# A change to a kernel

A Trainium2 kernel in Tile for eight cores. Each change is traced through the code before it is run; then its result is given, and at the end why.

## The inputs

From the reference program:

~~~python
kernel_name = 'mk_vit_tower_d1_tok_img1024_r4_765c38'
~~~

The reference program's inputs, by name, type and shape, before any split over the cores:

~~~text
x: bfloat16 [16, 3, 96, 96]
L0_tok_W: bfloat16 [256, 768]
L0_tok_b: bfloat16 [256]
L0_tok_class_token: bfloat16 [1, 1, 256]
L0_tok_pos_embedding: bfloat16 [1, 37, 256]
L0_attn_Wq: bfloat16 [256, 1024]
L0_attn_bq: bfloat16 [1024]
L0_attn_Wk: bfloat16 [256, 1024]
L0_attn_bk: bfloat16 [1024]
L0_attn_Wv: bfloat16 [256, 1024]
L0_attn_bv: bfloat16 [1024]
L0_attn_Wo: bfloat16 [1024, 256]
L0_attn_bo: bfloat16 [256]
L0_ffn_router_w: bfloat16 [256, 8]
L0_ffn_router_b: bfloat16 [8]
L0_ffn_w1: bfloat16 [8, 256, 1024]
L0_ffn_b1: bfloat16 [8, 1024]
L0_ffn_w2: bfloat16 [8, 1024, 256]
L0_ffn_b2: bfloat16 [8, 256]
~~~

## The kernel

This version passes the check below.

~~~python
from contextlib import ExitStack
import numpy as np
import ml_dtypes
import concourse.bass as bass
from concourse import mybir
from concourse.masks import make_identity
BF = mybir.dt.bfloat16
F32 = mybir.dt.float32
AF = mybir.ActivationFunctionType
ALU = mybir.AluOpType
AX = mybir.AxisListType
ET = mybir.EngineType
ALL = ("core_a", "core_b", "hbm")
GROUPS = [list(range(8))]
T = 74
N = 37
CAP = 93
BIG = 512.0
PW = (48, 56, 56, 56, 40)
PO = tuple(slice(sum(PW[:k]), sum(PW[:k + 1])) for k in range(len(PW)))
C_SEL, C_TRI, C_IOTA, C_NI = 0, 128, 202, 298
C_END = 384
BANK = {2: 2, 0: 3, 4: 4, 1: 5, 3: 6, 5: 7}
def input_shard_spec():
    return {
        "x": (ALL, None, None, None),
        "L0_ffn_w1": (ALL, None, None),
        "L0_ffn_b1": (ALL, None),
        "L0_ffn_w2": (ALL, None, None),
        "L0_ffn_b2": (ALL, None),
    }
def _consts():
    c = np.zeros((128, C_END), np.float32)
    for n in range(T):
        i = n % N
        c[i, C_SEL + n] = 1.0
        c[37 if i == 0 else 38, C_SEL + n] = 1.0
    a = np.arange(T)
    c[:T, C_TRI:C_TRI + T] = (a[:, None] < a[None, :]) - BIG * np.eye(T)
    c[:, C_IOTA:C_IOTA + CAP] = np.arange(CAP)[None, :]
    for j in range(N):
        c[j, C_NI + j] = -1.0
        c[64 + j, C_NI + N + j] = -1.0
    return c.astype(ml_dtypes.bfloat16)
def kernel(tc, ins, outs):
    nc = tc.nc
    ins = {k: v[tuple(slice(None) for _ in v.shape)] for k, v in ins.items()}
    out = outs[0][:, :, :]
    consts = nc.inline_tensor(_consts(), name="cst")
    with (
        tc.sbuf_pool(name="sb", bufs=1) as sb,
        tc.psum_pool(name="pp", bufs=1) as pp,
        nc.allow_low_precision(reason="bf16 operands"),
        tc.manual_schedule(engines={ET.PE, ET.Activation, ET.DVE, ET.Pool, ET.SP}),
    ):
        _body(tc, nc, ins, out, consts, sb, pp)
def _body(tc, nc, ins, out, consts, sb, pp):
    starters = {}
    keep = []
    def st(shape, dt, name):
        return sb.tile(shape, dt, name=name)
    def bank(slot, name, shape=(128, 512), dt=F32):
        keep.append(pp.tile(list(shape), dt, name=name, offset=2048 * BANK[slot], bufs=1))
        return keep[-1]
    def pair(slot, name):
        keep.append(pp.tile([128, 2, 512], F32, name=name, offset=2048 * BANK[slot], bufs=1))
        return keep[-1]
    def mm(o, lhsT, rhs, key):
        p0 = o.base_partition()
        q = tuple(range(p0 // 32, (p0 + o.shape[0] - 1) // 32 + 1))
        d = starters.setdefault(key if isinstance(key, str) else id(key), {})
        first = [x for x in q if x in d]
        assert len(first) in (0, len(q))
        nc.tensor.matmul(o, lhsT, rhs, start=not first, stop=True, skip_group_check=True)
        for x in q:
            d[x] = True
    xs = st([72, 768], BF, "xs")
    xr = st([72, 6, 128], BF, "xr")
    wn = st([128, 2, 768], BF, "wn")
    cst = st([128, C_END], BF, "cst")
    pb = st([128, 256], BF, "pb")
    wq = st([128, 2, 1024], BF, "wq")
    wk = st([128, 2, 1024], BF, "wk")
    wv = st([128, 2, 1024], BF, "wv")
    wo = st([128, 8, 256], BF, "wo")
    w1 = st([128, 2, 1024], BF, "w1")
    w2 = st([128, 8, 256], BF, "w2")
    rw = st([128, 2, 8], BF, "rw")
    bk = st([128, 128], BF, "bk")
    bv = st([128, 1024], BF, "bv")
    bq = st([128, 1024], BF, "bq")
    b1 = st([128, 1024], BF, "b1")
    bs = st([128, 512], BF, "bs")
    rb = st([T, 8], BF, "rb")
    bo, b2 = bs[:, 0:256], bs[:, 256:512]
    def kxm(nm):
        a = ins[nm] if "attn" in nm else ins[nm][0]
        return a.rearrange("(c p) d -> p c d", p=128)
    nc.scalar.preload_act_table_set("natural_log_exp_and_others")
    nc.vector.memset(pb[:], 0.0)
    nc.sync.dma_start(out=xs[:], in_=ins["x"].rearrange("b c (g p) w -> (b c g) (p w)", p=8))
    nc.scalar.dma_start(out=wn[:, 0], in_=ins["L0_tok_W"][0:128, :])
    nc.sync.dma_start(out=wn[:, 1], in_=ins["L0_tok_W"][128:256, :])
    nc.scalar.dma_start(out=cst[:], in_=consts[:, :])
    nc.scalar.dma_start(out=rw[:], in_=ins["L0_ffn_router_w"].rearrange("(c p) d -> p c d", p=128))
    wos = st([128, 256], BF, "wos")
    identt = st([128, 128], BF, "ident")
    make_identity(nc, identt[:])
    nc.gpsimd.dma_start(out=pb[37:38, :], in_=ins["L0_tok_class_token"][0])
    nc.gpsimd.dma_start(out=pb[38:39, :], in_=ins["L0_tok_b"].unsqueeze(0))
    ident = identt[:]
    sel = cst[:, C_SEL:C_SEL + T]
    tri = cst[0:T, C_TRI:C_TRI + T]
    iota = cst[:, C_IOTA:C_IOTA + CAP]
    negI = [cst[b * 64:b * 64 + N, C_NI + b * N:C_NI + b * N + N] for b in range(2)]
    iota2 = st([T, CAP, 2], BF, "iota2")
    hT = st([128, 8, 128], BF, "hT")
    ones = st([128, 256], BF, "ones")
    nc.vector.memset(ones[:], 1.0)
    stt = {}
    for tag in "ab":
        stt[tag] = st([T, 5, 3], F32, "stt" + tag)
        nc.vector.memset(stt[tag][:, 4, 0:2], 0.0)
        nc.vector.memset(stt[tag][:, 4, 2:3], 256e-5)
    pT = st([128, 6, T], BF, "pT")
    nc.vector.memset(pT[:].rearrange("p k (b t) -> p k b t", b=2)[:, :, :, 0:1], 0.0)
    xnT = st([128, 2, 128], BF, "xnT")
    nc.vector.memset(xnT[:, :, N:64], 0.0)
    nc.vector.memset(bv[:], 0.0)
    nc.vector.memset(bk[:], 0.0)
    nc.vector.memset(bq[:], 0.0)
    fours = st([128, 64], BF, "fours")
    nc.vector.memset(fours[:], BIG / 128)
    c256 = st([128, 128], BF, "c256")
    nc.vector.memset(c256[:], 1.0 / 256)
    nc.vector.memset(bs[:], 0.0)
    pid = nc.vector.partition_id()
    def half(w, nm, hf):
        nc.sync.dma_start(out=w[:, :, hf * 512:hf * 512 + 512], in_=kxm(nm)[:, :, hf * 512:hf * 512 + 512])
    nc.sync.dma_start(out=pb[0:37, :], in_=ins["L0_tok_pos_embedding"][0])
    half(wk, "L0_attn_Wk", 0)
    half(wq, "L0_attn_Wq", 0)
    nc.gpsimd.dma_start(out=bv[0:1, :], in_=ins["L0_attn_bv"].unsqueeze(0))
    nc.gpsimd.dma_start(out=bq[0:1, :], in_=ins["L0_attn_bq"].unsqueeze(0))
    pidp = nc.gpsimd.partition_id()
    nc.gpsimd.dma_start(out=wos[:], in_=ins["L0_attn_Wo"][bass.ds(pidp * 128, 128), :])
    nc.sync.dma_start(out=bo[0:1, :], in_=ins["L0_attn_bo"].unsqueeze(0))
    nc.sync.dma_start(out=b2[0:1, :], in_=ins["L0_ffn_b2"])
    half(wk, "L0_attn_Wk", 1)
    half(wq, "L0_attn_Wq", 1)
    half(wv, "L0_attn_Wv", 0)
    half(wv, "L0_attn_Wv", 1)
    for w, nm, ends in ((wo, "L0_attn_Wo", (4, 8)), (w1, "L0_ffn_w1", (1, 2)), (w2, "L0_ffn_w2", (2, 4, 6, 8))):
        for lo, hi in zip((0,) + ends, ends):
            nc.sync.dma_start(out=w[:, lo:hi], in_=kxm(nm)[:, lo:hi])
    nc.gpsimd.dma_start(out=rb[0:T, :], in_=ins["L0_ffn_router_b"].unsqueeze(0).to_broadcast([T, 8]))
    wall = st([128, 8, 16], BF, "wall")
    NP = len(PW)
    xall = st([T, 8, 256], BF, "xall")
    mall = st([T, 8, 8], BF, "mall")
    oall = [st([CAP, 8, PW[k]], BF, f"oall{k}") for k in range(NP)]
    fall = st([T, 8, 256], BF, "fall")
    cm = tc.collective(replica_groups=GROUPS, shared_outs=[wall[:], mall[:], xall[:], fall[:]] + [o[:] for o in oall], sems=4 + NP)
    cc = cm.__enter__()
    sw, s0, s1, s2 = cc.sems[0:4]
    so = cc.sems[4:]
    def warm(o, n, cols=256):
        for _ in range(n):
            nc.tensor.matmul(o[:, 0:cols], ones[:, 0:128], ones[:, 0:cols], start=True, stop=True, skip_group_check=True)
    hps = [pp.tile([128, 512], F32, name=f"h{q}", offset=2048 * q, bufs=1) for q in range(2)]
    hx = [hps[q][0:T, 0:128] for q in range(2)]
    cols = [slice(0, 128), slice(128, 256)]
    warm(bank(5, "w0"), 8)
    for q in range(2):
        warm(hps[q], 1, 128)
    xrv = xr[:].rearrange("r w (p q) -> r w p q", p=8)
    xv = xs[:].rearrange("r (p w q) -> r w p q", p=8, w=6)
    nc.scalar.copy(xrv[:, 4:6], xv[:, 4:6])
    nc.scalar.dma_start(out=bk[0:8, :], in_=ins["L0_attn_bk"].rearrange("(c p) -> c p", p=128))
    for k in range(2):
        nc.vector.tensor_copy(xrv[:, 2 * k:2 * k + 2], xv[:, 2 * k:2 * k + 2])
    wT = st([128, 6, 256], BF, "wT")
    def wtrans(dh, hk):
        t = [bank((2, 4, 0, 2)[2 * dh + hk], f"wa{dh}{hk}", (128, 3, 64), BF), bank((3, 5, 1, 3)[2 * dh + hk], f"wb{dh}{hk}", (128, 3, 64), BF)]
        for kt in range(3):
            for r in range(2):
                for c in range(2):
                    k0 = (hk * 3 + kt) * 128 + c * 64
                    nc.tensor.transpose(t[r][c * 64:c * 64 + 64, kt, :], wn[r * 64:r * 64 + 64, dh, k0:k0 + 64], ident[r * 64:r * 64 + 64, r * 64:r * 64 + 64])
        for r in range(2):
            d0 = dh * 128 + r * 64
            (nc.scalar.copy, nc.vector.tensor_copy)[r](wT[:, 3 * hk:3 * hk + 3, d0:d0 + 64], t[r][:])
    xT = [bank(q, f"xT{q}", (128, 3, 72), BF) for q in range(2)]
    for gw in range(6):
        nc.tensor.transpose(xT[gw // 3][:, gw % 3, :], xr[:, gw, :], ident[0:72, 0:72])
    for q in range(2):
        for b in range(2):
            for half in range(2):
                o = pT[:].rearrange("p (c hf) t -> p c hf t", hf=2)[:, :, half, b * N + 1:b * N + 37].rearrange("p c (g w) -> p c g w", w=6)[:, :, :, q * 3:q * 3 + 3]
                i = xT[q][:].rearrange("p w (b c g h) -> p b h c g w", b=2, c=3, h=2)[:, b, half]
                (nc.vector.tensor_copy, nc.scalar.copy)[q](o, i)
    for dh in range(2):
        for hk in range(2):
            wtrans(dh, hk)
        nc.vector.memset(b1[:, dh * 512:dh * 512 + 512], 0.0)
    for q in range(2):
        for kt in range(6):
            mm(hx[q], pT[:, kt, :], wT[:, kt, cols[q]], hps[q])
        mm(hx[q], sel, pb[:, cols[q]], hps[q])
    def stats(tag, lv, mv):
        rs = st([T, 1], F32, "rs" + tag)
        for q in range(2):
            nc.vector.bn_stats(stt[tag][:, 2 * q:2 * q + 2].rearrange("p g s -> p (g s)"), hx[q])
        nc.vector.bn_aggr(mv, stt[tag][:])
        nc.scalar.activation(lv, mv[:, 1:2], AF.Ln)
        if tag == "a":
            nc.scalar.copy(biasT[:], btb[:, 0:16])
        nc.scalar.activation(rs[:], lv, AF.Exp, scale=-0.5)
        return rs
    q_ps = [bank(2, "q0"), bank(4, "q1")]
    v_ps = [bank(3, "v0"), bank(5, "v1")]
    biasT = st([128, 16], F32, "biasT")
    rwf = st([128, 2, 8], F32, "rwf")
    xm = st([T, 256], BF, "xm")
    xn = st([T, 256], BF, "xn")
    for hf in range(2):
        mm(v_ps[hf][0:101, :], ones[:, 0:101], bv[:, hf * 512:hf * 512 + 512], v_ps[hf])
    btb = bank(0, "btb")
    mm(btb[:, 0:8], bk[:], ident[:, 0:8], btb)
    for q in range(2):
        mm(btb[:, 8:16], c256[:], rw[:, q, :], btb)
    for q in range(2):
        mm(q_ps[q][:, 296:424], wos[:, cols[q]], ident, q_ps[q])
    for hf in range(2):
        for c4 in range(4):
            c = hf * 4 + c4
            mm(q_ps[hf][:, c4 * T:c4 * T + T], bq[:, c * 128:c * 128 + 128], ones[:, 0:T], q_ps[hf])
    wh = st([128, 2, 128 + T], BF, "wh")
    hbT = wh[:, :, 128:128 + T]
    mv = st([T, 2], F32, "mva")[:]
    rs = stats("a", bank(1, "lva")[0:T, 0:1], mv)
    rwc = st([128, 2, 2, 8], BF, "rwc")
    nc.gpsimd.tensor_tensor(rwf[:], rw[:], biasT[:, 8:16].unsqueeze(1).to_broadcast([128, 2, 8]), op=ALU.subtract)
    nc.gpsimd.tensor_copy(rwc[:, :, 0], rwf[:])
    nc.gpsimd.tensor_tensor(rwc[:, :, 1], rwf[:], rwc[:, :, 0], op=ALU.subtract)
    nc.gpsimd.dma_start(out=b1[0:1, :], in_=ins["L0_ffn_b1"])
    for q in range(2):
        nc.vector.tensor_scalar(xm[:, cols[q]], hx[q], mv[:, 0:1], None, op0=ALU.subtract)
    nc.vector.tensor_scalar(xn[:, cols[0]], xm[:, cols[0]], rs[:], None, op0=ALU.mult)
    nc.vector.tensor_scalar(xn[:, cols[1]], xm[:, cols[1]], rs[:], None, op0=ALU.mult)
    xo = xnT[:].rearrange("p q (b t) -> p q b t", b=2)[:, :, :, 0:N]
    for q in range(2):
        mm(q_ps[q][:, 424:424 + T], xm[:, cols[q]], ident[0:T, 0:T], q_ps[q])
        mm(q_ps[q][:, 424:424 + T], bo[:, cols[q]], ones[:, 0:T], q_ps[q])
    for q in range(2):
        tpq = bank(q, f"tp{q}", (128, T), BF)
        nc.tensor.transpose(tpq[:], xn[:, cols[q]], ident[0:T, 0:T])
        i = tpq[:].rearrange("p (b t) -> p b t", b=2)
        if q == 0:
            nc.scalar.copy(xo[:, q], i)
        else:
            nc.vector.tensor_copy(xo[:, q], i)
    for q in range(2):
        mm(hx[q], ones[:, 0:T], bo[:, cols[q]], hps[q])
    for q in range(2):
        nc.scalar.copy(wh[:, q], q_ps[q][:, 296:424 + T])
    wr_ps = hps[1][:, 496:512]
    wrl = st([128, 16], F32, "wrl")
    wrf = st([128, 8], F32, "wrf")
    wr = st([128, 2, 8], BF, "wr")
    HC = 4 * N
    qT = [st([128, 4 * T + 32], BF, f"qT{hf}") for hf in range(2)]
    for hf in range(2):
        nc.vector.memset(qT[hf][:, 4 * T:], 0.0)
    kT = [st([128, 4 * T], BF, f"kT{hf}") for hf in range(2)]
    v = st([128, 1024], BF, "v")
    aT = st([128, 8, T], BF, "aT")
    MW = (64, 37)
    pt = {}
    k_ps = [None, None]
    def qk(hf, which, lo=0, hi=4):
        w = (wq, wk)[which]
        if which == 1 and lo == 0:
            k_ps[hf] = bank(hf, f"k{hf}")
        ps = (q_ps, k_ps)[which][hf]
        for q in range(2):
            for c4 in range(lo, hi):
                c = hf * 4 + c4
                mm(ps[:, c4 * T:c4 * T + T], w[:, q, c * 128:c * 128 + 128], xo[:, q], ps)
        s = slice(hf * 4 + lo, hf * 4 + hi)
        sT = slice(lo * T, hi * T)
        i = ps[:, lo * T:hi * T]
        if which == 0:
            nc.scalar.copy(qT[hf][:, sT], i)
        else:
            nc.vector.tensor_tensor(kT[hf][:, sT].rearrange("p (c t) -> p c t", t=T), i.rearrange("p (c t) -> p c t", t=T), biasT[:, s].unsqueeze(2).to_broadcast([128, hi - lo, T]), op=ALU.add)
    def vmm(hf, q, eng=None):
        ps = v_ps[hf]
        s = slice(hf * 512, hf * 512 + 512)
        mm(ps[0:101, :], xnT[:, q, 0:101], wv[:, q, s], ps)
        if eng:
            eng(v[0:101, s], ps[0:101, :])
    S_ps = {}
    def scores(hf):
        S = S_ps[hf] = pair((2, 4)[hf], f"s{hf}")
        for which in range(2):
            for c4 in range(4):
                for b in range(2):
                    for par in range(2):
                        r0 = par * 64
                        g = b if which else b ^ par
                        l, r = (kT[hf], qT[hf]) if which else (qT[hf], kT[hf])
                        t0 = c4 * T + b * N
                        mm(S[g * 64:g * 64 + MW[g], par, which * 256 + c4 * N:which * 256 + c4 * N + N], l[r0:r0 + 64, t0:t0 + MW[g]], r[r0:r0 + 64, t0:t0 + N], f"s{hf}{par}")
    ms = {}
    def rowmax(hf):
        m = ms[hf] = st([128, 2, 4], BF, f"m{hf}")
        nc.vector.tensor_reduce(m[0:101], S_ps[hf][0:101, :, 0:HC].rearrange("p a (c j) -> p a c j", j=N), axis=AX.X, op=ALU.max)
    pt = {}
    def probs(hf):
        S = S_ps[hf]
        for c4 in range(4):
            for b in range(2):
                for par in range(2):
                    g = b ^ par
                    mm(S[b * 64:b * 64 + MW[b], par, 256 + c4 * N:256 + c4 * N + N], ms[hf][g * 64:g * 64 + N, par, c4:c4 + 1].to_broadcast([N, MW[b]]), negI[g], f"s{hf}{par}")
        p = pt[hf] = st([128, 2, HC], BF, f"p{hf}")
        nc.scalar.activation(p[0:101], S[0:101, :, 256:256 + HC], AF.Exp)
    o_ps = {}
    l_ps = {}
    ld = {}
    rd = {}
    def sums(hf):
        if hf:
            ld[0] = pair(4, "l1")
            l = l_ps[1] = [ld[0][:, b, 0:HC] for b in range(2)]
        else:
            l = l_ps[0] = [h[:, 128:128 + HC] for h in hps]
        for par in range(2):
            for b in range(2):
                nc.tensor.matmul(l[b][par * 64:par * 64 + 64], ones[b * 64:b * 64 + N, 0:64], pt[hf][b * 64:b * 64 + N, par], start=hf == 1, stop=True, skip_group_check=True)
    def log0(b):
        nc.scalar.activation(l_ps[0][b], l_ps[0][b], AF.Ln)
    def recip0():
        rd[0] = st([128, 2, HC], F32, "rd0")
        for b in range(2):
            nc.scalar.activation(rd[0][:, b], l_ps[0][b], AF.Exp, scale=-1.0)
    halves = [slice(0, HC // 2), slice(HC // 2, HC)]
    def recip1():
        l = ld[0]
        d = [st([128, 2, HC // 2], F32, f"ld{k}")[:] for k in range(2)]
        rd[1] = st([128, 2, HC], F32, "rd1")
        for k in range(2):
            nc.scalar.activation(d[k], l[:, :, halves[k]], AF.Ln)
        for k in range(2):
            nc.scalar.activation(rd[1][:, :, halves[k]], d[k], AF.Exp, scale=-1.0)
    def values(hf):
        o = o_ps[hf] = pair((2, 3)[hf], f"o{hf}")
        for c4 in range(4):
            for b in range(2):
                for par in range(2):
                    hd = (hf * 4 + c4) * 2 + par
                    mm(o[par * 64:par * 64 + 64, b, c4 * N:c4 * N + N], v[b * 64:b * 64 + N, hd * 64:hd * 64 + 64], pt[hf][b * 64:b * 64 + N, par, c4 * N:c4 * N + N], f"o{hf}{b}")
    def norm(hf):
        for s in halves:
            c = slice(hf * 4 + s.start // N, hf * 4 + s.stop // N)
            nc.vector.tensor_tensor(aT[:, c, :].rearrange("p c (b i) -> p b c i", b=2), o_ps[hf][:, :, s].rearrange("p b (c i) -> p b c i", i=N), rd[hf][:, :, s].rearrange("p b (c i) -> p b c i", i=N), op=ALU.mult)
    def vcopy(hf, lo=0, hi=512):
        nc.vector.tensor_copy(v[0:101, hf * 512 + lo:hf * 512 + hi], v_ps[hf][0:101, lo:hi])
    qk(0, 1)
    qk(0, 0)
    qk(1, 1)
    qk(1, 0)
    for q in range(2):
        nc.tensor.matmul(wr_ps, wh[:, q, 0:128], rwc[:, q].rearrange("p k e -> p (k e)"), start=False, stop=True, skip_group_check=True)
    nc.scalar.copy(wrl[:], wr_ps)
    nc.gpsimd.tensor_tensor(wrf[:], wrl[:, 0:8], wrl[:, 8:16], op=ALU.add)
    nc.gpsimd.tensor_copy(wr[:, 0], wrf[:])
    nc.gpsimd.tensor_tensor(wr[:, 1], wrf[:], wr[:, 0], op=ALU.subtract)
    scores(0)
    rowmax(0)
    vmm(0, 0)
    scores(1)
    rowmax(1)
    for k in range(2):
        s = slice(8 * k, 8 * k + 8)
        cc.remote_dma_broadcast_einops(wall[:, :, s], wr[:].rearrange("p k e -> p (k e)")[:, s], remote_sem=sw, repeat="R p f -> S p R f")
    probs(0)
    vmm(0, 1)
    vcopy(0)
    vmm(1, 0)
    sums(0)
    log0(0)
    probs(1)
    vmm(1, 1)
    vcopy(1)
    log0(1)
    recip0()
    values(0)
    sums(1)
    recip1()
    norm(0)
    values(1)
    def wo_rows(*qc):
        for q, cs in qc:
            for c in cs:
                mm(hx[q], aT[:, c, :], wo[:, c, cols[q]], hps[q])
    lg = bank(4, "lg")
    def wo_lg(cs):
        for k in range(2):
            for c in cs:
                mm(lg[0:T, 0:8], aT[:, c, :], wall[:, c, k * 8:k * 8 + 8], lg)
    wo_rows((0, (0, 1)), (1, (0, 1)))
    wo_rows((0, (2, 3)), (1, (2, 3)))
    norm(1)
    nc.vector.tensor_copy(iota2[:], iota[0:T].unsqueeze(2).to_broadcast([T, CAP, 2]))
    wo_rows((0, (4, 5)), (1, (4,)))
    wo_rows((0, (6, 7)), (1, (5, 6, 7)))
    for q in range(2):
        for k in range(2):
            mm(lg[0:T, 0:8], hbT[:, q, :], rwc[:, q, k, :], lg)
    cc.wait_inc(sw, 32, acquire=[wall[:]])
    wo_lg(range(8))
    xm2 = st([T, 128], BF, "xm2")
    mv = st([T, 2], F32, "mvb")[:]
    rs = stats("b", bank(5, "lvb")[0:T, 0:1], mv)
    nc.vector.tensor_scalar(xm2[:], hx[0], mv[:, 0:1], None, op0=ALU.subtract)
    lgt = st([T, 8], F32, "lgt")
    nc.vector.scalar_tensor_tensor(lgt[:], lg[0:T, 0:8], rs[:], rb[:], op0=ALU.mult, op1=ALU.add)
    nmr = st([T, 1], F32, "nmr")
    nc.vector.tensor_scalar(nmr[:], mv[:, 0:1], rs[:], -1.0, op0=ALU.mult, op1=ALU.mult)
    warm(bank(0, "wx"), 4)
    xb = st([T, 256], BF, "xb")
    XC = 84
    xc = [slice(0, XC), slice(XC, 256)]
    nc.scalar.activation(xb[:, 0:XC], xm2[:, 0:XC], AF.Copy, scale=rs[:])
    nc.scalar.activation(xb[:, 128:256], hx[1], AF.Identity, scale=rs[:], bias=nmr[:])
    m8 = st([T, 8], F32, "m8")
    nc.vector.max(m8[:], lgt[:])
    mask = st([T, 8], BF, "mask")
    nc.vector.tensor_scalar(mask[:], lgt[:], m8[:, 1:2], None, op0=ALU.is_ge)
    nc.vector.tensor_scalar(xb[:, XC:128], xm2[:, XC:128], rs[:], None, op0=ALU.mult)
    nm = st([T, 1], F32, "nm")
    nc.vector.tensor_scalar(nm[:], m8[:, 0:1], -1.0, None, op0=ALU.mult)
    ge = st([T, 8], F32, "ge")
    gs = st([T, 1], F32, "gs")
    nc.scalar.activation(ge[:], lgt[:], AF.Exp, bias=nm[:], accum_out=gs[:])
    nc.scalar.preload_act_table(AF.Gelu)
    gr = st([T, 1], F32, "gr")
    nc.vector.reciprocal(gr[:], gs[:])
    gw = st([T, 8], F32, "gw")
    nc.vector.tensor_scalar(gw[:], ge[:], gr[:], None, op0=ALU.mult)
    keys = [bank(0, "key0"), bank(2, "key1")]
    kvs = [k[0:T, 0:32] for k in keys]
    fs = [bank(4, "f0"), bank(5, "f1")]
    def fbias(c):
        f = fs[c // 2]
        mm(f[:, (c % 2) * CAP:(c % 2) * CAP + CAP], b1[:, c * 128:c * 128 + 128], ones[:, 0:CAP], f)
    for c in range(4):
        fbias(c)
    for q in range(2):
        mm(kvs[q], ones[:, 0:T], fours[:, 0:32], keys[q])
    hres = st([T, 256], F32, "hres")
    for q in range(2):
        nc.scalar.copy(hres[:, cols[q]], hx[q])
    eo = [hps[k][:, 320:320 + PW[k]] for k in range(2)]
    def eo_mm(k, lhsT, rhs):
        nc.tensor.matmul(eo[k], lhsT, rhs[:, PO[k]], start=False, stop=True, skip_group_check=True)
    warm(bank(1, "we"), 7)
    Sa = st([T, 3, CAP], BF, "Sa")
    Sd = st([T, 1, CAP], BF, "Sd")
    Sb = st([T, CAP, 2], BF, "Sb")
    Sc = [st([T, CAP], BF, f"Sc{k}") for k in range(2)]
    kb = st([T, 4], F32, "kb")
    kbh = st([T, 2], BF, "kbh")
    SoT = st([CAP, 8, 128], BF, "SoT")
    nc.gpsimd.memset(SoT[:, :, T:128], 0.0)
    nc.gpsimd.memset(hT[:, :, CAP:128], 0.0)
    kall = st([T, 64], F32, "kall")
    ko = st([T, 8], F32, "ko")
    k3 = [kv.rearrange("p (r e) -> p r e", e=8) for kv in kvs]
    def onehot(o, lo, n):
        kk = k3[0][:, lo:lo + n, bass.ds(pid, 1)].to_broadcast([T, n, CAP])
        nc.vector.tensor_tensor(o[:], iota[0:T].unsqueeze(1).to_broadcast([T, n, CAP]), kk, op=ALU.is_equal)
    with ExitStack() as stack:
        stack.push(cm)
        cc.remote_dma_broadcast_einops(xall[:, :, xc[0]], xb[:, xc[0]], remote_sem=s1, repeat="R p f -> S p R f")
        cc.remote_dma_broadcast_einops(mall[:], mask[:], remote_sem=s0, repeat="R p f -> S p R f")
        cc.remote_dma_broadcast_einops(xall[:, :, xc[1]], xb[:, xc[1]], remote_sem=s1, repeat="R p f -> S p R f")
        cc.wait_inc(s0, 16, acquire=[mall[:]])
        mf = mall[:].rearrange("p r e -> p (r e)")
        for q in range(2):
            mm(kvs[q], tri, mf[:, 32 * q:32 * q + 32], keys[q])
            for d in range(1, 4 + 4 * q):
                lo = max(d, 4 * q)
                mm(keys[q][0:T, 8 * lo - 32 * q:32], ones[0:T, 0:T], mf[:, 8 * (lo - d):8 * (4 + 4 * q - d)], keys[q])
        onehot(Sa, 0, 3)
        nc.vector.tensor_copy(kb[:].unsqueeze(2), k3[1][:, :, bass.ds(pid, 1)])
        nc.gpsimd.tensor_scalar(Sc[1][:], iota[0:T, :], kb[:, 3:4], None, op0=ALU.is_equal)
        nc.vector.tensor_copy(kbh[:].unsqueeze(2), k3[1][:, 0:2, bass.ds(pid, 1)])
        onehot(Sd, 3, 1)
        nc.vector.tensor_tensor(Sb[:], iota2[:], kbh[:].unsqueeze(1).to_broadcast([T, CAP, 2]), op=ALU.is_equal)
        nc.vector.tensor_scalar(Sc[0][:], iota[0:T, :], kb[:, 2:3], None, op0=ALU.is_equal)
        St = [Sa[:, 0], Sa[:, 1], Sa[:, 2], Sd[:, 0], Sb[:, :, 0], Sb[:, :, 1], Sc[0][:], Sc[1][:]]
        cc.wait_inc(s1, 32, acquire=[xall[:]])
        for q in range(2):
            nc.vector.tensor_copy(kall[:, 32 * q:32 * q + 32], kvs[q])
        nc.vector.tensor_copy(ko[:].unsqueeze(1), kall[:].rearrange("p (r e) -> p r e", e=8)[:, bass.ds(pid, 1), :])
        warm(bank(3, "wf"), 1)
        xg = [bank(3, "xg0"), bank(1, "xg1")]
        for r in range(8):
            for dc in range(2):
                mm(xg[dc][:, 0:CAP], xall[:, r, dc * 128:dc * 128 + 128], St[r], xg[dc])
        fs += [bank(0, "f2"), bank(2, "f3")]
        for c in range(4, 8):
            fbias(c)
        for k in range(2):
            eo_mm(k, ones[:, 0:128], b2)
        xgT = st([128, 2, CAP], BF, "xgT")
        nc.vector.tensor_copy(xgT[:, 0, :], xg[0][:, 0:CAP])
        nc.scalar.copy(xgT[:, 1, :], xg[1][:, 0:CAP])
        eok = [bank(3, "eo2"), bank(1, "eo3"), bank(4, "eo4")]
        eo += [e[:, 0:PW[2 + k]] for k, e in enumerate(eok)]
        for c2 in range(4):
            f = fs[c2]
            for q in range(2):
                for j in range(2):
                    c = c2 * 2 + j
                    mm(f[:, j * CAP:j * CAP + CAP], w1[:, q, c * 128:c * 128 + 128], xgT[:, q, :], f)
            if c2 == 3:
                for k in range(3):
                    mm(eo[2 + k], ones[:, 0:128], b2[:, PO[2 + k]], eok[k])
            nc.scalar.activation(hT[:, c2 * 2:c2 * 2 + 2, 0:CAP], f[:, 0:2 * CAP].rearrange("p (c t) -> p c t", c=2), AF.Gelu)
        So = st([T, 8, CAP], BF, "So")
        for e in range(8):
            nc.vector.tensor_scalar(So[:, e, :], iota[0:T, :], ko[:, e:e + 1], gw[:, e:e + 1], op0=ALU.is_equal, op1=ALU.mult)
        sp = [bank((0, 5)[k], f"sot{k}", (128, 4, T), BF) for k in range(2)]
        eb = st([CAP, 256], BF, "eb")
        def out_pieces(kjs):
            for k, j in kjs:
                for c in (2 * j, 2 * j + 1):
                    eo_mm(k, hT[:, c, :], w2[:, c, :])
                if j == 3:
                    (nc.scalar.copy, nc.vector.tensor_copy)[k % 2](eb[:, PO[k]], eo[k][0:CAP])
        out_pieces(((0, 0), (1, 0), (2, 0), (3, 0), (4, 0), (0, 1), (1, 1), (0, 2), (1, 2), (0, 3), (1, 3), (2, 1), (2, 2), (2, 3), (3, 1), (3, 2), (3, 3)))
        for e in range(8):
            nc.tensor.transpose(sp[e // 4][0:CAP, e % 4, :], So[:, e, :], ident[0:T, 0:T])
        for k, cp in enumerate((nc.scalar.copy, nc.vector.tensor_copy)):
            cp(SoT[:, 4 * k:4 * k + 4, 0:T], sp[k][0:CAP])
        out_pieces(((4, 1), (4, 2), (4, 3)))
        for n in range(NP):
            cc.remote_dma_broadcast_einops(oall[n][:], eb[:, PO[n]], remote_sem=so[n], repeat="R p f -> S p R f")
        for n in range(NP):
            cc.wait_inc(so[n], 16, acquire=[oall[n][:]])
        fo = [st([T, PW[n]], BF, f"fo{n}") for n in range(NP)]
        for n in range(NP):
            cb_ps = bank((2, 3, 1, 4, 0)[n], f"cmb{n}")
            for e in range(8):
                mm(cb_ps[:, 0:PW[n]], SoT[:, e, :], oall[n][:, e, :], cb_ps)
            nc.vector.tensor_tensor(fo[n][:], cb_ps[0:T, 0:PW[n]], hres[:, PO[n]], op=ALU.add)
        for n in range(NP):
            cc.remote_dma_broadcast_einops(fall[:, :, PO[n]], fo[n][:], remote_sem=s2, repeat="R p f -> S p R f")
        cc.wait_inc(s2, 16 * NP, acquire=[fall[:]])
    nc.sync.dma_start(out=out.rearrange("b n d -> (b n) d").rearrange("(r p) d -> p r d", p=T), in_=fall[:])
~~~

## The check

Each version is built for the chip and then run in the instruction-level simulator with its race detector on. The run must end, and the outputs must be finite and agree with the reference within bounds. A version can fail by a data race, a semaphore race, a deadlock, NaN or inf, wrong values, a read of memory that it has not written, or a refusal by the build. The simulator fills memory that was never written with NaN and refuses most reads of bytes that still belong to an earlier tile. Tile gives a tile its slot at its first write; tiles of one tag take their slots in the order in which the code first writes them, while other ready work may be reordered; a deadlock over slots is found when the kernel is built.

## Change 1, to the kernel above

~~~diff
--- before.py
+++ after.py
@@ -167,7 +167,8 @@
     def warm(o, n, cols=256):
         for _ in range(n):
             nc.tensor.matmul(o[:, 0:cols], ones[:, 0:128], ones[:, 0:cols], start=True, stop=True, skip_group_check=True)
-    hps = [pp.tile([128, 512], F32, name=f"h{q}", offset=2048 * q, bufs=1) for q in range(2)]
+    hp = pp.tile([128, 2, 512], F32, name="hp", offset=0, bufs=1)
+    hps = [hp[:, q] for q in range(2)]
     hx = [hps[q][0:T, 0:128] for q in range(2)]
     cols = [slice(0, 128), slice(128, 256)]
     warm(bank(5, "w0"), 8)
@@ -205,8 +206,8 @@
         nc.vector.memset(b1[:, dh * 512:dh * 512 + 512], 0.0)
     for q in range(2):
         for kt in range(6):
-            mm(hx[q], pT[:, kt, :], wT[:, kt, cols[q]], hps[q])
-        mm(hx[q], sel, pb[:, cols[q]], hps[q])
+            mm(hx[q], pT[:, kt, :], wT[:, kt, cols[q]], f"h{q}")
+        mm(hx[q], sel, pb[:, cols[q]], f"h{q}")
     def stats(tag, lv, mv):
         rs = st([T, 1], F32, "rs" + tag)
         for q in range(2):
@@ -244,8 +245,7 @@
     nc.gpsimd.tensor_copy(rwc[:, :, 0], rwf[:])
     nc.gpsimd.tensor_tensor(rwc[:, :, 1], rwf[:], rwc[:, :, 0], op=ALU.subtract)
     nc.gpsimd.dma_start(out=b1[0:1, :], in_=ins["L0_ffn_b1"])
-    for q in range(2):
-        nc.vector.tensor_scalar(xm[:, cols[q]], hx[q], mv[:, 0:1], None, op0=ALU.subtract)
+    nc.vector.tensor_scalar(xm[:].rearrange("t (q d) -> t q d", q=2), hp[0:T, :, 0:128], mv[:, 0:1], None, op0=ALU.subtract)
     nc.vector.tensor_scalar(xn[:, cols[0]], xm[:, cols[0]], rs[:], None, op0=ALU.mult)
     nc.vector.tensor_scalar(xn[:, cols[1]], xm[:, cols[1]], rs[:], None, op0=ALU.mult)
     xo = xnT[:].rearrange("p q (b t) -> p q b t", b=2)[:, :, :, 0:N]
@@ -261,7 +261,7 @@
         else:
             nc.vector.tensor_copy(xo[:, q], i)
     for q in range(2):
-        mm(hx[q], ones[:, 0:T], bo[:, cols[q]], hps[q])
+        mm(hx[q], ones[:, 0:T], bo[:, cols[q]], f"h{q}")
     for q in range(2):
         nc.scalar.copy(wh[:, q], q_ps[q][:, 296:424 + T])
     wr_ps = hps[1][:, 496:512]
@@ -343,8 +343,7 @@
         nc.scalar.activation(l_ps[0][b], l_ps[0][b], AF.Ln)
     def recip0():
         rd[0] = st([128, 2, HC], F32, "rd0")
-        for b in range(2):
-            nc.scalar.activation(rd[0][:, b], l_ps[0][b], AF.Exp, scale=-1.0)
+        nc.scalar.activation(rd[0][:], hp[:, :, 128:128 + HC], AF.Exp, scale=-1.0)
     halves = [slice(0, HC // 2), slice(HC // 2, HC)]
     def recip1():
         l = ld[0]
@@ -404,7 +403,7 @@
     def wo_rows(*qc):
         for q, cs in qc:
             for c in cs:
-                mm(hx[q], aT[:, c, :], wo[:, c, cols[q]], hps[q])
+                mm(hx[q], aT[:, c, :], wo[:, c, cols[q]], f"h{q}")
     lg = bank(4, "lg")
     def wo_lg(cs):
         for k in range(2):
@@ -463,6 +462,7 @@
     hres = st([T, 256], F32, "hres")
     for q in range(2):
         nc.scalar.copy(hres[:, cols[q]], hx[q])
+    hps = [pp.tile([128, 512], F32, name=f"e{q}", offset=2048 * q, bufs=1) for q in range(2)]
     eo = [hps[k][:, 320:320 + PW[k]] for k in range(2)]
     def eo_mm(k, lhsT, rhs):
         nc.tensor.matmul(eo[k], lhsT, rhs[:, PO[k]], start=False, stop=True, skip_group_check=True)
~~~

### Trace

1. The hunks, in order.
 - Hunk 1: the tiles `h0` and `h1` (PSUM banks 0 and 1) become one tile `hp` [128, 2, 512] F32 at offset 0, and `hps[q]` becomes the view `hp[:, q]`.
 - Hunk 2: the twelve `pT` matmuls and two `sel` matmuls use the key `f"h{q}"`.
 - Hunk 3: two `xm` subtractions become one, reading `hp[0:T, :, 0:128]`.
 - Hunk 4: the `bo` matmul into `hx` gets the string key.
 - Hunk 5: two `Exp` activations in `recip0` become one over `hp[:, :, 128:276]`.
 - Hunk 6: the key in `wo_rows`.
 - Hunk 7: after `hres`, `hps` is rebound to new tiles `e0`, `e1` at offsets 0 and 2048; `eo[0]` and `eo[1]` now lie in them.

2. Space and geometry of `hp`. It takes 2 × 512 × 4 = 4096 bytes, banks 0 and 1. `BANK` has values 2 to 7 only, so `bank` and `pair` reach at lowest byte 4096. `pair(3, ...)` is banks 6 and 7 and `pair(4, ...)` is 4 and 5. Nothing else touches banks 0 and 1 until `e0`, `e1`. The views work as before: `hps[q][0:T, 0:128]` slices an AP, as `bo[0:1, :]` already does on `bs[:, 0:256]`. Each matmul output stays in one bank: 512 × 4 bytes per `q`.

3. Keys. Is any mm on banks 0 and 1 left with the old key? The callers are `pT`, `sel`, `bo` and `wo_rows`, and all four are changed. For q = 0: kt = 0 finds no entry in "h0", so `start=True` on quadrants 0, 1, 2 (T = 74, (74−1)//32 = 2). kt = 1 to 5, `sel`, `bo` and all eight `wo` matmuls find all three quadrants, so `start=False`. q = 1 is the same under "h1". Other string keys are `s00`…`s11` and `o00`…`o11`; no clash. The flags equal the earlier ones.

4. The merged `xm`. Output `xm[:].rearrange("t (q d) -> t q d", q=2)` is [74, 2, 128] with column q·128 + d, the same column as `cols[q]`. The input is [74, 2, 128] with a step of 512 elements between banks, inside the tile's own 1024-element row. It is a single PSUM tensor input, F32, on VectorE, with `mv[:, 0:1]` from SBUF as scalar. Dim 0 carries the partitions. `norm` already reads two banks of a pair on this engine.
 Who writes the data: both q loops and `sel`, before `stats`. Who writes next: the `bo` matmul, later in code and on the same tile, so Tile orders it after the read. `xn` and the `xm` matmuls read `xm` after. Closed.

5. Could PE be writing bank 0 or 1 while this longer read runs? PE work between is `v_ps`, `btb`, `q_ps`, `tp0` (bank 3), `tp1` (bank 5). None is in 0 or 1. The next PE write there is `bo`, tracked against `hp`. The collision that the Trainium skill's PSUM page describes does not arise.

6. The merged `recip0`. `l_ps[0] = [h[:, 128:128 + HC] for h in hps]`; HC = 148, so columns 128 to 275 of each bank. `sums(0)` is called while `hps` still holds the `hp` views, so the closure sees the right list. It writes par = 0, partitions 0–63, and par = 1, 64–127, for b = 0 and 1: all 128 partitions of both. `log0(0)` and `log0(1)` rewrite both in place as logarithms, and both precede `recip0()`. The activation reads [128, 2, 148] and writes `rd0` [128, 2, 148]; element (p, b, j) stays at (p, b, j). `scale=-1.0` is kept. `recip1` already runs ScalarE over both banks of a pair. PE returns to banks 0 and 1 with `wo_rows`, after `norm(0)`, which reads `rd[0]`. Closed.

7. Written-bits for `sums(0)` under `start=False`. `warm(hps[q], 1, 128)` is a 128-partition `start=True` write: it clears all four quadrants of the bank and sets columns 0–127. The `kt = 0` start clears quadrants 0–2 again. Columns 128–275 are therefore clear, and the sums overwrite. In bank 1, `wr_ps` uses 496–511, also clear. For q = 0 and 1 this stays exactly as it was.

8. The new tiles. Is any read of `hp` left after `e0` and `e1` take its place? Remaining uses of `hx`: `stats("b")`, `xm2`, the `xb` Identity activation, then `nc.scalar.copy(hres[:, cols[q]], hx[q])`. All come before the first `eo_mm`, which sits after the `xg` loop. `wr_ps` was copied to `wrl` long before. After rebinding, `hps` is used only in `eo`. So `hp` can be released after the `hres` copies, and `e0`'s first write waits for that. No later instruction of `hp` exists, so no cycle: every `hp` accessor is earlier in every engine's code order.

9. The first write into `e0` is `eo_mm(0, ones[:, 0:128], b2)`, with `start=False`. What does it add to? The bits belong to physical PSUM, by the Trainium skill's PSUM page, and do not follow tile names. Columns of `eo[0]` are 320–367 and of `eo[1]` 320–375. Writes to those banks since the clearing `warm`: 0–127, 128–275, and 496–511 in bank 1. None touches 320–375 on any quadrant, quadrant 3 included, which only `warm` cleared. The bits are clear, so the `b2` matmul overwrites all 128 partitions and sets the bits; no stale or NaN data is added.

10. Does that count as a read of an earlier tile's bytes? With the bit clear, the old value is not used, and `e0` takes its slot at this write. Whether the builder treats a `start=False` output of a fresh tile as a read is not shown by the printed lines. Every other fresh tile here gets a `start=True` write first, so this is the one new pattern. Nothing printed supports a refusal.

11. Later `eo` accumulation: `hT[:, c, :]` × `w2` adds for c = 0 to 7 on k = 0 and 1. All eight c occur for k = 0 through pieces (0,0), (0,1), (0,2), (0,3), and likewise for k = 1. No `start=True` is issued in banks 0 or 1 in between. The reads are `eo[k][0:CAP]`, partitions 0–92, within what `b2` wrote. ScalarE reads bank 0 and VectorE bank 1, each after its last matmul on its own tile. Banks 3 (`sot0`) and 7 (`sot1`) are apart.

12. Tile lifetime: `hp` is held by its name and by the `recip0` closure, and `e0`, `e1` by `hps`. Semaphores, collectives and SBUF tiles are unchanged, so their counts (32, 16, 16·NP) stay.

13. Weighing. Merged operands are legal, shapes match, and flags are unchanged. The riskiest new access is the first `start=False` matmul into `e0`; it is closed by `warm(hps[q], 1, 128)` clearing the whole bank and by no write to columns 320–375 since. The remaining doubt is how the checker treats that fresh tile; a failure there would most likely be a refused read. The forecast is a pass.

Verdict before the run: it passes the check (chance of passing: 77 in 100).

### Result

The version passed the check.

## Why change 1 passed

A near version read memory that it had not written, or went out of bounds:

~~~text
concourse.bass_interp.WorkerFailure: Worker process crashed during simulation: 1 (exit code 1), 2 (exit code 1), 3 (exit code 1), 4 (exit code 1), 5 (exit code 1), 6 (exit code 1), 7 (exit code 1), 8 (exit code 1)
Worker 1 raised RuntimeError: Attempt to read data for psum tensor hp_347 (id: 20) accessed memory that's potentially conflicting with
- h0_194 (line 170, id: 1)
- h1_195 (line 170, id: 2)
~~~

From that version to this one:

~~~diff
--- before.py
+++ after.py
@@ -168,5 +168,6 @@
         for _ in range(n):
             nc.tensor.matmul(o[:, 0:cols], ones[:, 0:128], ones[:, 0:cols], start=True, stop=True, skip_group_check=True)
-    hps = [pp.tile([128, 512], F32, name=f"h{q}", offset=2048 * q, bufs=1) for q in range(2)]
+    hp = pp.tile([128, 2, 512], F32, name="hp", offset=0, bufs=1)
+    hps = [hp[:, q] for q in range(2)]
     hx = [hps[q][0:T, 0:128] for q in range(2)]
     cols = [slice(0, 128), slice(128, 256)]
@@ -245,7 +246,4 @@
     nc.gpsimd.tensor_tensor(rwc[:, :, 1], rwf[:], rwc[:, :, 0], op=ALU.subtract)
     nc.gpsimd.dma_start(out=b1[0:1, :], in_=ins["L0_ffn_b1"])
-    hp = pp.tile([128, 2, 512], F32, name="hp", offset=0, bufs=1)
-    hps = [hp[:, q] for q in range(2)]
-    hx[:] = [h[0:T, 0:128] for h in hps]
     nc.vector.tensor_scalar(xm[:].rearrange("t (q d) -> t q d", q=2), hp[0:T, :, 0:128], mv[:, 0:1], None, op0=ALU.subtract)
     nc.vector.tensor_scalar(xn[:, cols[0]], xm[:, cols[0]], rs[:], None, op0=ALU.mult)
~~~

Joining the two PSUM tiles could most easily have broken on the tile's name: the simulator refuses most reads of bytes that still belong to an earlier tile. That rule comes from the check's own text and from the near version's message.

The near version kept `h0` and `h1` for the early matmuls and made `hp` over offset 0 just before the merged subtraction. The first access under the name `hp` was then the read `hp[0:T, :, 0:128]`, and the run stopped with a read of `hp_347` that conflicts with `h0_194` and `h1_195`.

Here `hp = pp.tile([128, 2, 512], F32, name="hp", offset=0, bufs=1)` stands before `warm(hps[q], 1, 128)`, and `hps = [hp[:, q] for q in range(2)]` makes every early write a write of `hp`. The merged read therefore finds its own tile's data, in the same two banks as before.

The one later change of name goes the safe way. `e0` and `e1` appear after the `hres` copies, the last reads of `hp`, and their first access is a write: the `b2` matmul with `start=False`. By the Trainium skill's PSUM page, written-bits belong to physical PSUM. `warm` cleared the whole bank and no write since has touched columns 320 to 375, so that matmul overwrites.

On a chip. No chip run of this version is shown, and a pass in the simulator leaves that open.

The trace in hindsight. Steps 2, 4, 8 and 9 decided it: the writers of `hp` under its own name, its last read, and a write as the first access to `e0`. Step 10 is false in "Every other fresh tile here gets a `start=True` write first": `lva` and `lvb` are first written by a ScalarE `Ln` activation. That sentence did not carry the forecast. The doubt left open in steps 10 and 13, whether a `start=False` first write into a fresh tile is refused as a read, is settled for this simulator where the written-bits are clear, as here: it was accepted.

To carry over. When PSUM tiles are merged or renamed over the same bytes, check that the first access under each new name is a write, and that a first matmul with `start=False` meets columns whose written-bits are clear in the physical bank.
